# A change to a kernel

A Trainium2 kernel in raw Bass. Each change is traced through the code before it is run; then its result is given, and at the end why.

## The inputs

From the reference program:

~~~python
kernel_name = 'mk_seq_postln_d1_jaxref_r8_4b2c8f'
~~~

The reference program's inputs, by name, type and shape:

~~~text
L0_attn_hidden: float32 [4, 1024, 128]
L0_attn_norm1_w: float32 [128]
L0_attn_norm2_w: float32 [128]
L0_attn_g_wq: float32 [128, 128]
L0_attn_g_kv_down: float32 [128, 32]
L0_attn_g_k_up: float32 [32, 32]
L0_attn_g_v_up: float32 [32, 32]
L0_attn_g_wo: float32 [128, 128]
L0_attn_l_wq: float32 [128, 128]
L0_attn_l_wk: float32 [128, 32]
L0_attn_l_wv: float32 [128, 32]
L0_attn_l_wo: float32 [128, 128]
L0_ffn_sg_w: float32 [256, 128]
L0_ffn_su_w: float32 [256, 128]
L0_ffn_sd_w: float32 [128, 256]
L0_ffn_router_w: float32 [8, 128]
L0_ffn_routing_bias: float32 [8]
L0_ffn_wg: float32 [8, 256, 128]
L0_ffn_wu: float32 [8, 256, 128]
L0_ffn_wd: float32 [8, 128, 256]
~~~

## The kernel

This version passes the check below. Parts that the changes do not touch are left out, as marked.

~~~python
from contextlib import ExitStack
import concourse.bass as bass
from concourse import mybir
F32 = mybir.dt.float32
U32 = mybir.dt.uint32
F16 = mybir.dt.float16
ALU = mybir.AluOpType
ACT = mybir.ActivationFunctionType
AX = mybir.AxisListType
P = 128
D = 128
HEADS, GROUPS, HD = 16, 4, 8
REP = HEADS // GROUPS
B, S = 4, 1024
TPB = S // P
TILES = B * TPB
WINDOW = 32
CT = 4
CN = CT * P
CHUNKS = TILES // CT
QK = (HEADS + GROUPS) * HD
KV = GROUPS * HD
PROJ = QK + KV
VW = 32
# ... lines 25 to 31 stand in the diff
    return steps.index(name) + 1
LAYERS = 2
SLOT_COLS = 2 * BANK
RING_SLOTS, PROB_SLOTS = 2, 6
SIDES = 2
LAG, SHUT_LAG, BAND_LAG, MASK_AT = 2, 4, 4, 2
KEYS = 32
BLOCKS_OF_KEYS = S // KEYS
GAIN = 2.0 ** 11
PARTS = 2
QUARTERS = PARTS * PARTS
TURNED = REP + 1
# ... lines 44 to 50 stand in the diff
SHARE_FIRST = (0, SHARE_TILES[0])
SHARE_BLOCKS = tuple(2 * n + EXPERTS for n in SHARE_TILES)
# ... lines 53 to 72 stand in the diff
CHUNK_ORDER = [(0, 0, 0), (0, 0, 1), (0, 1, 0), (0, 1, 1), (1, 0, 0), (0, 2, 0), (1, 0, 1), (0, 2, 1),
               (1, 1, 0), (0, 3, 0), (1, 1, 1), (0, 3, 1), (1, 2, 0), (1, 2, 1), (1, 3, 0), (1, 3, 1)]
PREPARE = [(0, "square"), (2, "sum"), (3, "invert"), (4, "refine"), (5, "scale"), (8, "turn_tokens"),
# ... lines 76 to 81 left out
SIDE_MOVES = {"turn_tokens": "move_tokens", "project": "rotate", "turn_values": "move_values", "turn_parts": "move_parts",
              "route_turn": "route_move", "route_logits": "route_bias", "choose_rank": "choose"}
# ... lines 84 to 90 stand in the diff
        self.engine, self.steps, self.semaphore, self.value = engine, steps, semaphore, value
    def __call__(self, name, instruction, *operands):
        before = self.value(nth(self.steps, name) - 1)
        if not isinstance(before, int) or before:
            self.engine.wait_ge(self.semaphore, before)
        instruction(*operands).then_inc(self.semaphore, 1)
def picked(part, name):
    return nth(P_DVE[part], name)
def choice_tiles(sb):
    most, blocks = max(SHARE_TILES), max(SHARE_BLOCKS)
    v = {n: sb(f"route_{n}", [P, most, EXPERTS]) for n in
         ("prob", "is_", "place", "pick1", "others", "pick2", "picks", "slot")}
    v["logits"] = [sb(f"route_logits{part}", [P, SHARE_TILES[part], EXPERTS]) for part in range(SHARES)]
    v.update({n: sb(f"tops_{n}", [P, most]) for n in ("top1", "first", "top2", "total", "slot1", "slot2")})
# ... lines 105 to 111 stand in the diff
    tiles, blocks, first_block = SHARE_TILES[part], SHARE_BLOCKS[part], SHARE_BLOCK[part]
    wide = lambda ap: ap.unsqueeze(2).to_broadcast([P, tiles, EXPERTS])
    per_tile = lambda ap: ap[:].unsqueeze(1).to_broadcast([P, tiles, EXPERTS])
    of_part = slice(SHARE_FIRST[part], SHARE_FIRST[part] + tiles)
    logit = v["logits"][part][:]
    prob, is_, place, pick1, others, pick2, picks, slot = (
# ... lines 118 to 128 stand in the diff
        step("top1", dve.tensor_reduce, top1, prob, AX.X, ALU.max)
    if stage == "first":
# ... lines 131 to 136 stand in the diff
        step("top2", dve.tensor_reduce, top2, others, AX.X, ALU.max)
        step("is2", dve.tensor_tensor, is_, others, wide(top2), ALU.is_equal)
        step("place2", dve.tensor_tensor, place, is_, per_tile(rank), ALU.mult)
    if stage == "third":
        step("first2", dve.tensor_reduce, first, place, AX.X, ALU.max)
        step("pick2", dve.tensor_tensor, pick2, place, wide(first), ALU.is_equal)
        step("picks", dve.tensor_tensor, picks, pick1, pick2, ALU.add)
    if stage == "totals":
        step("totals", dve.tensor_copy, scan[0][:, SCAN:SCAN + tiles, :], ranked[1])
# ... lines 146 to 151 left out
        step("over", dve.tensor_tensor, over,
             scanned[:, SCAN + tiles - 1, :].unsqueeze(2).to_broadcast([P, EXPERTS, tiles]),
             st["multiples"][:, 0:tiles].unsqueeze(1).to_broadcast([P, EXPERTS, tiles]), ALU.is_gt)
        step("blocks", dve.tensor_reduce, v["blocks"][:], over, AX.X, ALU.add)
    if stage == "ends":
        step("ends", dve.tensor_copy, ends[0][:, 4:], v["blocks"][:])
# ... lines 158 to 161 left out
        step("base", dve.tensor_scalar, v["base"][:], ends[1][:, 3:3 + EXPERTS], float(P),
             float(first_block * P), ALU.mult, ALU.add)
# ... lines 164 to 167 left out
        step("slot1", dve.tensor_reduce, slot1, is_, AX.X, ALU.add)
        step("chosen2", dve.tensor_tensor, is_, slot, pick2, ALU.mult)
        step("slot2", dve.tensor_reduce, slot2, is_, AX.X, ALU.add)
    if stage == "slot2":
        step("index1", dve.tensor_copy, index[:, of_part, 0], slot1)
        step("index2", dve.tensor_copy, index[:, of_part, 1], slot2)
    if stage == "past":
        step("past", dve.tensor_tensor, past,
             st["numbers"][:, 0:blocks].unsqueeze(2).to_broadcast([P, blocks, EXPERTS]),
             ends[1][:, 4:].unsqueeze(1).to_broadcast([P, blocks, EXPERTS]), ALU.is_ge)
        step("expert", dve.tensor_reduce, expert, past, AX.X, ALU.add)
        step("weights_at", dve.tensor_scalar, expert, expert, float(EXPERTS - 1), 1.0, ALU.min, ALU.add)
        step("table", dve.tensor_scalar, table[:, first_block:first_block + blocks], expert, float(WEIGHTS), None, ALU.mult)
# ... lines 181 to 188 stand in the diff
    def add_local(bank):
        nonlocal step
# ... lines 191 to 210 left out
def attention_layers(nc, st):
    x, ident, ident_half, band, select = (st[k] for k in ("x", "ident", "ident_half", "band", "select"))
    order, banks = slot_order()
# ... lines 214 to 218 left out
    for n, (tile, kt, pair, step) in enumerate(order):
# ... lines 220 to 229 left out
    tiles = list(last_step)
    tiles.sort(key=last_step.get)
# ... lines 232 to 236 left out
    slots = [(position[tile], kt, pair) for tile, kt, pair, _ in order]
# ... lines 238 to 261 left out
    before = {}
    for q in sorted(range(QTILES), key=first_weighed.get):
        before[q] = next((p for p in sorted(range(QTILES), key=first_weighed.get, reverse=True)
                          if bank_of[p] == bank_of[q] and first_weighed[p] < first_weighed[q]), None)
# ... lines 266 to 272 left out
        for chunk, start in zip(CHUNK_ORDER, starts):
# ... lines 274 to 302 left out
    for chunk, start in zip(CHUNK_ORDER, starts):
# ... lines 304 to 316 left out
    with ExitStack() as ctx:
        def sb(name, shape, dt=F32):
            return ctx.enter_context(nc.sbuf_tensor(name, shape, dt))
        def ps(name, shape, dt=F32):
            return ctx.enter_context(nc.psum_tensor(name, shape, dt))
        def sem(name):
            return ctx.enter_context(nc.semaphore(name))
        def two(name, shape, dt=F32):
            return [sb(f"{name}{p}", shape, dt) for p in range(2)]
        qs, ks, kd, va, vd = (st[k] for k in ("qs", "ks", "kd", "va", "vd"))
        prob = sb("prob", [P, PROB_SLOTS * SLOT_COLS])
# ... lines 328 to 362 left out
        choice, half = st["choice"], st["half"]
# ... lines 364 to 367 left out
        squared, summed, logged, inverted = (sem(n) for n in ("squared", "summed", "logged", "inverted"))
# ... lines 369 to 374 left out
        rows_cleared = sem("rows_cleared")
        r_loaded, r_dve, r_powered, r_turned, r_moved, r_logits, route_made = (
            sem(n) for n in ("r_loaded", "r_dve", "r_powered", "r_turned", "r_moved", "r_logits",
                             "route_made"))
        p_dve, p_exped, p_ranked = (sem(n) for n in ("p_dve", "p_exped", "p_ranked"))
# ... lines 380 to 383 left out
        def after(engine, semaphore, value):
            if value > 0:
                engine.wait_ge(semaphore, value)
# ... lines 387 to 417 left out
        @block.sync
        def _(sp):
# ... lines 420 to 432 stand in the diff
            sp.wait_ge(rows_cleared, 16)
        @block.gpsimd
        def _(pool):
# ... lines 436 to 448 left out
            def scale(chunk, k):
                pool.wait_ge(summed, SUM * (k + 1))
# ... lines 451 to 454 left out
            def add(chunk, k):
# ... lines 456 to 490 left out
            def make_band():
# ... lines 492 to 494 left out
                for n in range(2):
                    for g in range(GROUPS):
                        rows = half_band[g * KEYS:(g + 1) * KEYS, :]
                        pool.affine_select(out=rows, in_=rows, compare_op=ALU.is_ge, fill=0.0,
                                           base=n * (WINDOW - 1), pattern=[[-1 if n else 1, 2 * KEYS]],
# ... lines 500 to 526 left out
            def make_route():
                pool.memset(half[:], -0.5).then_inc(route_made, 1)
                pool.memset(st["ones"][:], 1.0).then_inc(route_made, 1)
                pool.memset(st["earlier"][:], 1.0).then_inc(route_made, 1)
# ... lines 531 to 536 stand in the diff
                pool.wait_ge(route_made, ROUTE_MADE)
            def route_power(chunk, k):
                pool.wait_ge(r_dve, route_value(k, "var_eps"))
                pool.tensor_tensor(r_rstd[:], r_rstd[:], half[:], ALU.pow).then_inc(r_powered, 1)
                issued(r_powered, k + 1)
# ... lines 542 to 552 stand in the diff
                if s in shut_at:
                    shut_later(shut_at[s])
# ... lines 555 to 566 left out
        def _(act):
            def invert(chunk, k):
                act.wait_ge(summed, SUM * k + 2)
# ... lines 570 to 598 left out
        def _(dve):
# ... lines 600 to 654 left out
            def move_values(chunk, k):
# ... lines 656 to 661 left out
                blocks = vd[b % 2][:, c * CN // KEYS:(c + 1) * CN // KEYS, :].rearrange("p (t b) m -> p b t m", b=4)
                for g in range(GROUPS):
                    rows = slice(g * KEYS, (g + 1) * KEYS)
# ... lines 665 to 671 left out
            def normalise(chunk, k):
# ... lines 673 to 675 left out
                dve.tensor_tensor(heads(sqh[:]), heads(roped[:]),
                                  hi[:].unsqueeze(2).to_broadcast([P, CT * QK // HD, HD]),
                                  ALU.mult).then_inc(norm, 1)
# ... lines 679 to 685 left out
            def move_parts(chunk, k, j):
                layer, b, c = chunk
                dve.wait_ge(turned, turn_value(k, j))
                if b >= QUERY_BATCHES and not layer:
                    dve.wait_ge(scored, batch_scored(b - QUERY_BATCHES))
                if j == TURNS - 1:
                    if layer:
                        after(dve, keys_out, GROUPS * local_number[chunk])
# ... lines 694 to 701 stand in the diff
                dve.wait_ge(weighed, tile_weighed[q])
                after(dve, heads_ready, q)
                dve.transpose(sums[:].rearrange("p r b v -> p (r b v)"), ps_v[bank_of[q]][:].rearrange("p r q -> p (r q)")
                              ).then_inc(sums_turned, 1)
            def heads_of(q):
# ... lines 707 to 710 left out
                dve.tensor_tensor(on[:].rearrange("p b r d -> p r b d"), sums[:, :, :, 0:HD],
                                  rden[:].unsqueeze(3).to_broadcast([P, REP, P // VW, HD]),
                                  ALU.mult).then_inc(heads_ready, 1)
# ... lines 714 to 716 left out
            def add_tokens(q):
# ... lines 718 to 720 left out
                dve.tensor_tensor(tile, tile, ps_v[bank_of[q]][:, 1:2, :], ALU.add).then_inc(added, 1)
# ... lines 722 to 743 left out
                route_step(k)("sum", dve.tensor_tensor, of, of, r_in[:], ALU.add)
# ... lines 745 to 779 left out
        def _(pe):
# ... lines 781 to 869 left out
            def weigh(w):
# ... lines 871 to 887 left out
                if layer:
                    blocks = key_blocks(qt)
                    for m, (kb, at_query, width, at_col) in enumerate(blocks):
                        last = pe.matmul(bank[:, :, at_query:at_query + width], vd[b % 2][:, kb, :],
# ... lines 892 to 895 left out
                for g in range(GROUPS):
                    last = pe.matmul(bank[g * VW:(g + 1) * VW, :, :], va[b % VALUE_BATCHES][:, kt, g, :],
                                     probs_at(n + g // 2, g % 2 * BANK, BANK).rearrange("p (r q) -> p r q", q=P),
                                     start=w == firsts[q], stop=w == lasts[q])
                last.then_inc(weighed, 1)
# ... lines 901 to 914 left out
PAIRS = BLOCKS // 2
SHARE_PAIRS = tuple(n // 2 for n in SHARE_BLOCKS)
RING = 4
GROUP = 4
# ... lines 919 to 944 stand in the diff
    with ExitStack() as ctx:
        def sb(name, shape, dt=F32):
            return ctx.enter_context(nc.sbuf_tensor(name, shape, dt))
        def ps(name, shape, dt=F32):
            return ctx.enter_context(nc.psum_tensor(name, shape, dt))
        def sem(name):
            return ctx.enter_context(nc.semaphore(name))
# ... lines 952 to 970 stand in the diff
        ps_x = ps("ps_x", [P, CT, P])
        ps_r = ps("ps_r", [P, 3, SHARE_TILES[1], EXPERTS])
# ... lines 973 to 988 stand in the diff
        def part_of(m):
            return int(m >= SHARE_PAIRS[0])
        def chunk(c):
            return slice(c * CT, (c + 1) * CT)
        def routed(n):
            return SEQUENCE[n][0] == "routed"
# ... lines 995 to 1002 left out
        TURNED = sorted(TURN_AT, key=TURN_AT.get)
        block = ctx.enter_context(nc.Block())
# ... lines 1005 to 1015 stand in the diff
        def _(pool):
            def late_power():
                pool.wait_ge(l_dve, nth(LATE_STEPS, "var_eps"))
                pool.tensor_tensor(rstd[CHUNKS][:], rstd[CHUNKS][:], st["half"][:], ALU.pow).then_inc(l_rstd, 1)
            def dispatch():
                pool.wait_ge(p_dve, picked(1, "index2"))
                for t in range(SHARE_FIRST[1], TILES):
                    for k in range(2):
# ... lines 1024 to 1051 stand in the diff
                act.wait_ge(gates, n + 1)
                after(act, hiddens, n - 1)
                act.activation(gated[n % 2][:], gate(n), ACT.Silu).then_inc(silus, 1)
            def move_rows(m):
                act.wait_ge(rows_turned, m + 1)
                after(act, gates, ROUTED_AT[m] - 1)
                act.activation(rows_t[m % 2][:], ps_x[:, 0:2, :], ACT.Copy).then_inc(rows_moved, 1)
            def move_tokens(c):
                act.wait_ge(tokens_turned, TURNED.index(c) + 1)
                act.activation(tokens_t[:, chunk(c), :], ps_x[:], ACT.Copy).then_inc(tokens_moved, 1)
            def move_hidden(n):
# ... lines 1063 to 1072 stand in the diff
                              ).then_inc(out_stored[f % 2], 16)
            def normed(f):
                act.wait_ge(f_dve[f], nth(END, "shift"))
# ... lines 1076 to 1080 left out
            for step in STEPS:
                if step < len(SEQUENCE):
                    silu(step)
                    if step + 1 < len(SEQUENCE) and routed(step + 1):
# ... lines 1085 to 1092 stand in the diff
                    act.wait_ge(l_dve, nth(LATE_STEPS, "logit"))
                    act.activation(choice["logits"][1][:], choice["logits"][1][:], ACT.Exp, scale=-1.0).then_inc(p_exped, 1)
                for f in [f for f, when in END_AT.items() if when + END_STEPS == step]:
# ... lines 1096 to 1098 left out
        def _(dve):
# ... lines 1100 to 1103 left out
            def each(step, name, instruction, *operands):
                for t in range(CT):
                    step(f"{name}{t}", instruction, *(o(t) if callable(o) else o for o in operands))
# ... lines 1107 to 1113 left out
            def multiply(n):
# ... lines 1115 to 1121 left out
                dve.tensor_tensor(to, up(n), gated[n % 2][:], ALU.mult).then_inc(hiddens, 1)
            def move_y(n):
# ... lines 1124 to 1150 stand in the diff
            norm(step, x[:, late, :], CHUNKS)
            dve.wait_ge(l_rstd, 1)
# ... lines 1153 to 1158 stand in the diff
                if n == LATE_AT + 1:
                    dve.wait_ge(l_logits, 1)
# ... lines 1161 to 1170 left out
                for f in [f for f, when in END_AT.items() if when == n]:
                    dve.wait_ge(y_out, SHARED_AT[2 * f + 1] + 1)
                    norm(end_step(f), acc[:, chunk(f), :], f)
                for f in [f for f, when in END_AT.items() if when + END_STEPS - 1 == n]:
                    dve.wait_ge(f_rstd, powers.index(f) + 1)
# ... lines 1176 to 1178 left out
        def _(pe):
            ahead = [[pe.alloc_register(f"ahead{s}_{k}") for k in range(2 * GROUP)] for s in range(2)]
            weights_at, side_moved = {}, {}
# ... lines 1182 to 1184 left out
            def load_weights(m):
                part = part_of(m)
                if part and m - GROUP < SHARE_PAIRS[0]:
                    pe.wait_ge(p_dve, picked(1, "table"))
                of = ahead[m // GROUP % 2]
# ... lines 1190 to 1192 left out
            def gate_up(n):
# ... lines 1194 to 1196 left out
                else:
                    pe.wait_ge(tokens_moved, TURNED.index(2 * m // CT) + 1)
                after(pe, hiddens, n - 1)
                if kind == "routed":
                    for t, e in enumerate(weights_at[m]):
                        last = pe.matmul(ps_gu[n % 2][:, t, :], rows_t[m % 2][:, t, :], weights[:, bass.ds(e, 2 * FF)],
                                         start=True, stop=True)
                else:
                    for f in range(2 * FF // P):
                        last = pe.matmul(ps_gu[n % 2][:, f // 2, f % 2 * 2 * P:(f % 2 + 1) * 2 * P],
                                         weights[:, f * P:(f + 1) * P], tokens_t[:, 2 * m:2 * m + 2, :], start=True, stop=True)
                last.then_inc(gates, 1)
            def turn_hidden(n):
                pe.wait_ge(hiddens, n + 1)
                after(pe, h_moved, SEQUENCE[n][1])
                for t in range(2):
                    for f in range(2):
                        last = pe.transpose(ps_h[:, f, t, :], hidden[n % 2][:, t, f * P:(f + 1) * P], ident[:])
                last.then_inc(h_turned, 1)
            def turn_rows(m):
                pe.wait_ge(rows_loaded[m % RING], 16 * (m // RING + 1))
# ... lines 1218 to 1224 stand in the diff
                side_moved["tokens"] = (tokens_moved, TURNED.index(c) + 1)
                for t in range(CT):
                    last = pe.transpose(ps_x[:, t, :], x[:, c * CT + t, :], ident[:])
                last.then_inc(tokens_turned, 1)
            def down(n):
# ... lines 1230 to 1235 left out
                for t in range(2):
                    for f in range(2):
                        at_col = 2 * FF + f * D
                        of = weights[:, bass.ds(weights_at[m][t] + at_col, D)] if kind == "routed" else \
                            weights[:, at_col:at_col + D]
                        last = pe.matmul(ps_y[:, t, :], hidden_t[n % 2][:, f, t, :], of, start=f == 0, stop=f == 1)
                last.then_inc(downs, 1)
# ... lines 1243 to 1249 stand in the diff
                    pe.matmul(ps_r[:, 2], st["ones"][:], picks, start=True, stop=True).then_inc(p_ranked, 1)
                if n < len(SEQUENCE):
# ... lines 1252 to 1258 left out
                if n == LATE_AT + 1:
                    pe.wait_ge(tokens_moved, 1)
                    for t in range(CT):
                        last = pe.matmul(ps_r[:, 0, t, :], tokens_t[:, LATE * CT + t, :], st["w_router"][:], start=True,
                                         stop=True)
                    last.then_inc(l_logits, 1)
                for c in turned_at(n):
                    if c == LATE:
                        pe.wait_ge(l_dve, nth(LATE_STEPS, f"token{CT - 1}"))
# ... lines 1268 to 1270 left out
def setup_phase(nc, ins, st):
    with ExitStack() as ctx:
# ... lines 1273 to 1275 left out
        loaded, latent_loaded, made, folded = (
            ctx.enter_context(nc.semaphore(n)) for n in ("loaded", "latent_loaded", "made", "folded"))
        block = ctx.enter_context(nc.Block())
        first = [
# ... lines 1280 to 1285 left out
        second = [
# ... lines 1287 to 1293 left out
        def _(sp):
            sp.dma_start(down_t[:], ins["g_kv_down_t"]).then_inc(latent_loaded, 16)
            sp.dma_start(up[:], ins["g_kv_up"]).then_inc(latent_loaded, 16)
            sp.dma_start(st["x"][:, 0:TPB, :], st["hidden_tiles"][:, 0:TPB, :]).then_inc(st["x_loaded"][0], 16)
            for to, of in second:
                sp.dma_start(to, of).then_inc(st["local_loaded"], 16)
        @block.scalar
        def _(act):
            for to, of in first:
                act.dma_start(to, of).then_inc(loaded, 16)
# ... lines 1304 to 1319 stand in the diff
            pe.matmul(ps_w[:], down_t[:], up[:], start=True, stop=True).then_inc(folded, 1)
        @block.vector
        def _(dve):
            dve.wait_ge(folded, 1)
            dve.tensor_copy(st["wall"][0][:, D:PROJ], ps_w[:]).then_inc(folded, 1)
            dve.wait_ge(folded, 2)
def program(nc, ins, out):
    with ExitStack() as ctx:
# ... lines 1328 to 1334 stand in the diff
            "select": sb("select", [P, 4, GROUPS, KEYS]),
            "wall": [sb(f"wall{n}", [P, PROJ]) for n in range(2)],
# ... lines 1337 to 1341 left out
        st.update(
            weights=sb("weights", [P, (1 + EXPERTS) * WEIGHTS]),
# ... lines 1344 to 1353 stand in the diff
        with ExitStack() as both:
            st.update(
                qs=[both.enter_context(nc.sbuf_tensor(f"qs{b}", [P, REP, S], F16)) for b in range(QUERY_BATCHES)],
                ks=[both.enter_context(nc.sbuf_tensor(f"ks{b}", [P, S], F16)) for b in range(QUERY_BATCHES)],
# ... lines 1358 to 1364 stand in the diff
def rotary(base):
    import numpy as np
# ... lines 1367 to 1369 left out
    return np.repeat(cos, 2, axis=1), np.stack([-sin, sin], axis=-1).reshape(S, HD)
def kernel(**inputs):
# ... lines 1372 to 1377 left out
    def by_turn(wq):
        return wq.reshape(D, GROUPS, REP, HD).transpose(0, 2, 1, 3).reshape(D, HEADS * HD)
# ... lines 1380 to 1385 stand in the diff
        "g_kv_up": np.concatenate([a["g_k_up"], a["g_v_up"]], axis=1), "g_wo": a["g_wo"],
        "l_wqkv": np.concatenate([by_turn(a["l_wq"]), a["l_wk"], a["l_wv"]], axis=1), "l_wo": a["l_wo"],
        "cos_g": cos_g, "sin_g": sin_g, "cos_l": cos_l, "sin_l": sin_l,
        "weights": np.concatenate([slices(a["sg_w"], a["wg"]), slices(a["su_w"], a["wu"]),
                                   down.reshape(P, 1 + EXPERTS, -1)], axis=2).reshape(D, -1),
# ... lines 1391 to 1396 stand in the diff
    nc = bacc.Bacc("TRN2", target_bir_lowering=False, num_devices=1)
    ins = {k[3:]: nc.dram_tensor(k, v.shape, mybir.dt.from_np(v.dtype), kind="ExternalInput").ap()
# ... lines 1399 to 1402 left out
~~~

## The check

Each version is built for the chip and then run in the instruction-level simulator with its race detector on. The run must end, and the outputs must be finite and agree with the reference within bounds. A version can fail by a data race, a semaphore race, a deadlock, NaN or inf, wrong values, a read of memory that it has not written, or a refusal by the build. The simulator fills memory that was never written with NaN and refuses most reads of bytes that still belong to an earlier tile.

## Change 1, to the kernel above

~~~diff
--- before.py
+++ after.py
@@ -25,7 +25,7 @@
 EXPERTS, FF = 8, 256
 UNITS = (1 + EXPERTS) * FF // P
 WEIGHTS = 2 * FF + FF // P * D
-EXPERT_LOADS, LOCAL_LOADS = 6, 5
+EXPERT_LOADS, LOCAL_LOADS = 7, 5
 RMS_EPS, LN_EPS = 1e-6, 1e-5
 BANK = 512
 def nth(steps, name):
@@ -44,7 +44,7 @@
 TURNS = 3
 LOCAL_STEPS = 2
 POST = 3
-VALUE_BATCHES, QUERY_BATCHES, ZEROS_IN = 3, 3, 2
+VALUE_BATCHES, QUERY_BATCHES = 3, 3
 SHARES = 2
 SHARE_CHUNKS = (4, 4)
 SHARE_TILES = tuple(CT * n for n in SHARE_CHUNKS)
@@ -53,20 +53,22 @@
 SHARE_BLOCK = (0, SHARE_BLOCKS[0])
 BLOCKS = sum(SHARE_BLOCKS)
 LATE = CHUNKS - 1
+TO_ROW, FIRST_EXPERT, GAIN, WEIGHT = range(D, D + 4)
+ROW = D + 4
 SCAN = 16
 SHIFTS = tuple(tuple(2 ** n for n in range(6) if 2 ** n < tiles) for tiles in SHARE_TILES)
 ROUTE = [(0, "route_add"), (1, "route_stats"), (2, "route_moments"), (4, "route_power"), (8, "route_token"), (10, "route_turn"), (12, "route_move"), (14, "route_logits"), (15, "route_bias")]
 CHOOSE = [(17, "choose_exp"), (18, "choose", "prob"), (19, "choose", "first"), (20, "choose", "second"),
-          (21, "choose", "third"), (23, "choose_rank"), (24, "choose", "totals"), (25, "choose", "scan"),
+          (21, "choose", "third"), (22, "choose", "weights"), (23, "choose_rank"), (24, "choose", "totals"), (25, "choose", "scan"),
           (26, "choose", "blocks"), (27, "choose", "ends"), (28, "choose", "slots"), (29, "choose", "slot1"),
-          (30, "choose", "slot2"), (31, "choose", "past"), (32, "choose", "weights")]
+          (30, "choose", "slot2"), (31, "choose", "past")]
 SEND = [(32 + i * 3 // 2, "send", i) for i in range(2 * SHARE_TILES[0])]
 ROUTE_AT = {0: 172, 1: 188, 2: 210, 3: 0, 4: 0, 5: 0, 6: 344}
-P_DVE = [["one_plus", "prob", "top1", "is1", "place1", "first1", "pick1", "others",
-         "top2", "is2", "place2", "first2", "pick2", "picks",
+P_DVE = [["one_plus", "prob", "top1", "is1", "place1", "first1", "mark", "pick1", "others",
+         "top2", "is2", "place2", "first2", "pick2", "picks", "total", "inverse", "weight2", "gain", "weight1",
          "totals", "earlier", *(f"scan{n}" for n in SHIFTS[part]), "over", "blocks", "ends", "ends1", "ends2",
          "ends4", "base", "slot", "slot_start", "chosen1", "slot1", "chosen2", "slot2",
-         "index1", "index2", "past", "expert", "weights_at", "table", "total", "inverse", "weight1", "weight2"] for part in range(SHARES)]
+         "index1", "index2", "past", "expert", "weights_at", "table"] for part in range(SHARES)]
 LOCAL_OFFSETS = {3: [2], 4: [2], 5: [2, 6], 6: [2, 6], 7: [2, 6]}
 LOCAL_INSIDE = {(b, qt): offsets for b in range(1, B) for qt, offsets in LOCAL_OFFSETS.items()} | {(B - 1, TPB - 1): [2, 6, 10, 14]}
 PAUSES = {(1, 3, CT): 38}
@@ -84,7 +86,7 @@
 SPACING = 14
 FIRST_STARTS = (-37, -16)
 CLEAR_VALUES_AT, BAND_AT, CLEAR_BLOCKS_AT = {-31: 1, -20: 2}, 1, {4: 0, 12: 1}
-ROUTE_CONSTANTS_AT, ROUTE_MADE = 20, 8
+ROUTE_CONSTANTS_AT, ROUTE_MADE = 20, 9
 BAND_STEPS, CLEARS = 17, 2 + GROUPS
 class Steps:
     def __init__(self, engine, steps, semaphore, value):
@@ -105,7 +107,7 @@
     v["scan"] = [sb(f"scan{p}", [P, SCAN + most, EXPERTS]) for p in range(2)]
     v["ends"] = [sb(f"ends{p}", [P, 4 + EXPERTS]) for p in range(2)]
     v.update(over=sb("over", [P, EXPERTS, most]), base=sb("base", [P, EXPERTS]), blocks=sb("blocks", [P, EXPERTS]),
-             past=sb("past", [P, blocks, EXPERTS]), expert=sb("expert", [P, blocks]))
+             past=sb("past", [P, blocks, EXPERTS]), expert=sb("expert", [P, BLOCKS]))
     return v
 def choose(dve, st, v, part, p_dve, ranked, stage):
     step = Steps(dve, P_DVE[part], p_dve, lambda n: n)
@@ -118,11 +120,10 @@
         v[n][:, 0:tiles, :] for n in ("prob", "is_", "place", "pick1", "others", "pick2", "picks", "slot"))
     top1, first, top2, total, slot1, slot2 = (
         v[n][:, 0:tiles] for n in ("top1", "first", "top2", "total", "slot1", "slot2"))
-    tops = (top1, top2)
     scan, ends, rank = v["scan"], v["ends"], st["rank"]
     scanned = scan[len(SHIFTS[part]) % 2]
-    past, expert, over = v["past"][:, 0:blocks, :], v["expert"][:, 0:blocks], v["over"][:, :, 0:tiles]
-    index, weight, table = st["index"], st["weight"], st["table"]
+    past, expert, over = v["past"][:, 0:blocks, :], v["expert"][:, first_block:first_block + blocks], v["over"][:, :, 0:tiles]
+    index, marked, table = st["index"], st["marked"], st["table"]
     if stage == "prob":
         step("one_plus", dve.tensor_scalar, logit, logit, 1.0, None, ALU.add)
         step("prob", dve.reciprocal, prob, logit)
@@ -131,6 +132,8 @@
         step("is1", dve.tensor_tensor, is_, prob, wide(top1), ALU.is_equal)
         step("place1", dve.tensor_tensor, place, is_, per_tile(rank), ALU.mult)
         step("first1", dve.tensor_reduce, first, place, AX.X, ALU.max)
+        step("mark", dve.tensor_scalar, marked[:, of_part, FIRST_EXPERT], first, -1.0, float(EXPERTS + 1), ALU.mult,
+             ALU.add)
         step("pick1", dve.tensor_tensor, pick1, place, wide(first), ALU.is_equal)
     if stage == "second":
         step("others", dve.scalar_tensor_tensor, others, pick1, -4.0, prob, ALU.mult, ALU.add)
@@ -181,8 +184,9 @@
     if stage == "weights":
         step("total", dve.tensor_tensor, total, top1, top2, ALU.add)
         step("inverse", dve.reciprocal, total, total)
-        for n in range(2):
-            step(f"weight{n + 1}", dve.tensor_tensor, weight[:, of_part, n], tops[n], total, ALU.mult)
+        step("weight2", dve.tensor_tensor, marked[:, of_part, WEIGHT], top2, total, ALU.mult)
+        step("gain", dve.tensor_tensor, top1, top1, top2, ALU.subtract)
+        step("weight1", dve.tensor_tensor, marked[:, of_part, GAIN], top1, total, ALU.mult)
 def slot_order():
     order, step, local = [], 0, iter((1, b, qt) for b in range(B) for qt in range(TPB))
     banks = {}
@@ -420,13 +424,11 @@
             for b in range(1, B):
                 of = slice(b * TPB, (b + 1) * TPB)
                 sp.dma_start(x[:, of, :], st["hidden_tiles"][:, of, :]).then_inc(st["x_loaded"][b], 16)
-            for name in ("weights", "w_router", "bias", "rank", "multiples", "numbers"):
+            for name in ("weights", "w_router", "bias", "rank", "multiples", "numbers", "ids"):
                 source = st["expert_ins"][name]
                 sp.dma_start(st[name][:], source if len(source.shape) > 1 else source.partition_broadcast(P)
                              ).then_inc(st["experts_loaded"], 16)
-            clear = st["x_rows"].rearrange("(p n) d -> p (n d)", p=P).rearrange("p (a n) -> p a n", n=D)
-            sp.dma_start(clear, st["zeros"].unsqueeze(1).to_broadcast([P, clear.shape[1], D])
-                         ).then_inc(rows_cleared, 16)
+            sp.dma_start(st["x_rows"], st["expert_ins"]["blank"]).then_inc(rows_cleared, 16)
             for k, chunk in enumerate(ROUTED):
                 after(sp, r_dve, route_value(k - 1, "sum"))
                 sp.dma_start(r_in[:], st["hidden_tiles"][:, tiles_of(chunk), :]).then_inc(r_loaded, 16)
@@ -531,6 +533,8 @@
                 for p in range(2):
                     pool.memset(choice["scan"][p][:], 0.0).then_inc(route_made, 1)
                     pool.memset(choice["ends"][p][:], 0.0).then_inc(route_made, 1)
+                pool.wait_ge(st["experts_loaded"], 16 * EXPERT_LOADS)
+                pool.tensor_copy(st["marked"][:, :, TO_ROW], st["ids"][:]).then_inc(route_made, 1)
                 pool.wait_ge(route_made, ROUTE_MADE - 1)
                 pool.affine_select(out=st["earlier"][:], in_=st["earlier"][:], compare_op=ALU.is_gt, fill=0.0, base=0,
                                    pattern=[[1, P]], channel_multiplier=-1).then_inc(route_made, 1)
@@ -542,11 +546,12 @@
             def send(chunk, k, i):
                 if i == 0:
                     pool.wait_ge(rows_cleared, 16)
+                    pool.wait_ge(route_made, ROUTE_MADE)
                     pool.wait_ge(p_dve, picked(0, "index2"))
                     pool.wait_ge(r_dve, route_value(k, TOKEN))
                 t, n = i // 2, i % 2
                 pool.indirect_dma_start(
-                    st["x_rows"], bass.IndirectOffsetOnAxis(ap=st["index"][:, t, n:n + 1], axis=0), x[:, t, :], None
+                    st["x_rows"], bass.IndirectOffsetOnAxis(ap=st["index"][:, t, n:n + 1], axis=0), st["marked"][:, t, :], None
                 ).then_inc(st["dispatched"], 16)
                 sent[0] = 16 * (i + 1)
             def attend(s):
@@ -694,8 +699,6 @@
                     to = k_rows[:] if layer else ks[b % QUERY_BATCHES][:, c * CN:(c + 1) * CN]
                     dve.tensor_copy(to, side_keys(chunk)).then_inc(parts_out, 1)
                     return
-                if b == ZEROS_IN:
-                    dve.wait_ge(rows_cleared, 16)
                 first = c * CN + j * 2 * P
                 dve.tensor_copy(qs[b % QUERY_BATCHES][:, :, first:first + 2 * P], side_parts(chunk, j)).then_inc(parts_out, 1)
             def turn_sums(q):
@@ -919,26 +922,23 @@
 SEQUENCE = [("routed", m) for m in range(PAIRS)] + [("shared", j) for j in range(TILES // 2)]
 ROUTED_AT = {m: n for n, (kind, m) in enumerate(SEQUENCE) if kind == "routed"}
 SHARED_AT = {j: n for n, (kind, j) in enumerate(SEQUENCE) if kind == "shared"}
-LATE_AT = 1
-PICK_AT = {"prob": 4, "first": 4, "second": 5, "third": 5, "totals": 6, "scan": 6, "blocks": 7, "ends": 7, "slots": 7,
-           "slot1": 8, "slot2": 8, "past": 9, "weights": 9}
+LATE_AT = 0
+PICK_AT = {"prob": 2, "first": 2, "second": 2, "third": 3, "weights": 3, "totals": 4, "scan": 4, "blocks": 4, "ends": 4,
+           "slots": 5, "slot1": 5, "slot2": 5, "past": 6}
 TURN_AT = {c: SHARED_AT[c * CT // 2] - 3 for c in range(LATE)} | {LATE: LATE_AT}
-GATHERED_AT = {0: 27, 1: 30, 2: 33, 3: 36, 4: 47, 5: 50, 6: 54, 7: 57}
+GATHERED_AT = {0: 32, 1: 34, 2: 36, 3: 38, 4: 47, 5: 49, 6: 52, 7: 57}
 END_AT = {f: max(SHARED_AT[2 * f + 1] + 2, GATHERED_AT[f]) for f in range(CHUNKS)}
-END_STEPS = 4
-POOL_ORDER = ([("gather", f, t) for f in range(4) for t in range(CT)]
-              + [("gather", 4, 0), ("gather", 4, 1), ("gather", 4, 2), ("gather", 4, 3), ("power", 0),
-                 ("gather", 5, 0), ("gather", 5, 1), ("power", 1), ("gather", 5, 2), ("gather", 5, 3), ("power", 2),
-                 ("gather", 6, 0), ("gather", 6, 1), ("power", 3), ("gather", 6, 2), ("gather", 6, 3), ("power", 4),
-                 ("gather", 7, 0), ("gather", 7, 1), ("power", 5), ("gather", 7, 2), ("gather", 7, 3), ("power", 6),
-                 ("power", 7)])
+END_STEPS = 2
+FINALS_AFTER = 33
+BEFORE_SEND = 5
 LAST = 2
 STEPS = range(0, len(SEQUENCE) + 7)
 def expert_phase(nc, ins, out, st):
     x, ident, weights, choice = (st[k] for k in ("x", "ident", "weights", "choice"))
-    index, weight, table, x_rows, dispatched = (st[k] for k in ("index", "weight", "table", "x_rows", "dispatched"))
+    index, table, x_rows, dispatched = (st[k] for k in ("index", "table", "x_rows", "dispatched"))
     late = slice(LATE * CT, CHUNKS * CT)
-    END = ([f"weighted{t}" for t in range(CT)] + [f"summed{t}" for t in range(CT)] + [f"stats{t}" for t in range(CT)]
+    MARKS = ["is_first", "to_row", "gain", "weight"]
+    END = (["first", "second"] + [f"stats{t}" for t in range(CT)]
            + [f"moments{t}" for t in range(CT)] + ["var_eps", "shift"])
     LATE_STEPS = (["sum"] + [f"stats{t}" for t in range(CT)] + [f"moments{t}" for t in range(CT)]
                   + ["var_eps"] + [f"token{t}" for t in range(CT)] + ["logit"])
@@ -952,19 +952,21 @@
         x_in = sb("x_in", [P, CT, D])
         tokens_t = sb("tokens_t", [P, TILES, P])
         acc = sb("acc", [P, TILES, D])
-        rows = [sb(f"rows{p}", [P, 2, D]) for p in range(RING)]
+        rows = [sb(f"rows{p}", [P, 2, ROW]) for p in range(RING)]
         rows_t = [sb(f"rows_t{p}", [P, 2, P]) for p in range(2)]
         gated = [sb(f"gated{p}", [P, 2, FF]) for p in range(2)]
         hidden = [sb(f"hidden{p}", [P, 2, FF]) for p in range(2)]
         hidden_t = [sb(f"hidden_t{p}", [P, 2, 2, P]) for p in range(2)]
-        y = [sb(f"y{p}", [P, 2, D]) for p in range(RING)]
-        gathered_y = [sb(f"gathered_y{f}", [P, 2, CT, D]) for f in range(CHUNKS)]
+        y = [sb(f"y{m}", [P, 2, D]) for m in range(PAIRS)]
+        to_row, of_weight = sb("to_row", [P, PAIRS, 2], U32), sb("of_weight", [P, PAIRS, 2])
+        is_first = sb("is_first", [P, 2])
+        chosen_y = [sb(f"chosen_y{f}", [P, CT, 2, D]) for f in range(CHUNKS)]
         result = [sb(f"result{p}", [P, CT, D]) for p in range(2)]
         stats = [sb(f"stats{f}", [P, CT, 6]) for f in range(CHUNKS + 1)]
         moments = [sb(f"moments{f}", [P, CT, 2]) for f in range(CHUNKS + 1)]
         rstd = [sb(f"rstd{f}", [P, CT]) for f in range(CHUNKS + 1)]
         shift = [sb(f"shift{f}", [P, CT]) for f in range(CHUNKS)]
-        y_rows = nc.dram_tensor("y_rows", [BLOCKS * P, D], F32).ap()
+        y_rows = nc.dram_tensor("y_rows", [2 * TILES * P + BLOCKS * P, D], F32).ap()
         ps_gu = [ps(f"ps_gu{p}", [P, 2, 2 * FF]) for p in range(2)]
         ps_h = ps("ps_h", [P, 2, 2, P])
         ps_y = ps("ps_y", [P, 2, D])
@@ -973,16 +975,18 @@
         x_loaded, l_dve, l_rstd, l_turned, l_moved, l_logits = (
             sem(n) for n in ("x_loaded", "l_dve", "l_rstd", "l_turned", "l_moved", "l_logits"))
         p_dve, p_exped, p_ranked = (sem(n) for n in ("p_dve", "p_exped", "p_ranked"))
-        rows_loaded, y_stored = ([sem(f"{n}{p}") for p in range(RING)] for n in ("rows_loaded", "y_stored"))
+        rows_loaded = [sem(f"rows_loaded{p}") for p in range(RING)]
+        marks_read = sem("marks_read")
+        y_sent = [sem(f"y_sent{part}") for part in range(SHARES)]
         rows_turned, rows_moved, tokens_turned, tokens_moved = (
             sem(n) for n in ("rows_turned", "rows_moved", "tokens_turned", "tokens_moved"))
         gates, silus, hiddens, h_turned, h_moved, downs, y_out = (
             sem(n) for n in ("gates", "silus", "hiddens", "h_turned", "h_moved", "downs", "y_out"))
-        gathered = [sem(f"gathered{f}") for f in range(CHUNKS)]
+        chosen = [sem(f"chosen{f}") for f in range(CHUNKS)]
         f_dve = [sem(f"f_dve{f}") for f in range(CHUNKS)]
         f_rstd, f_result, out_stored = sem("f_rstd"), sem("f_result"), [sem(f"out_stored{p}") for p in range(2)]
         results = sorted(END_AT, key=END_AT.get)
-        powers = [order[1] for order in POOL_ORDER if order[0] == "power"]
+        powers = results
         def after(engine, semaphore, value):
             if value > 0:
                 engine.wait_ge(semaphore, value)
@@ -1005,11 +1009,20 @@
         @block.sync
         def _(sp):
             sp.dma_start(x_in[:], st["hidden_tiles"][:, late, :]).then_inc(x_loaded, 16)
+            def load_chosen(part):
+                sp.wait_ge(y_sent[part], 16 * SHARE_BLOCKS[part])
+                for f in range(part * SHARE_CHUNKS[0], sum(SHARE_CHUNKS[:part + 1])):
+                    of = y_rows[2 * f * CN:2 * (f + 1) * CN, :].rearrange("(t p k) d -> p t k d", p=P, k=2)
+                    sp.dma_start(chosen_y[f][:], of).then_inc(chosen[f], 16)
             for m in range(PAIRS):
                 sp.wait_ge(dispatched, 16 * 2 * (SHARE_TILES[0] if part_of(m) == 0 else TILES))
                 after(sp, rows_turned, m - RING + 1)
+                after(sp, marks_read, len(MARKS) * (m - RING + 1))
                 sp.dma_start(rows[m % RING][:], x_rows[2 * m * P:2 * (m + 1) * P, :].rearrange("(t p) d -> p t d", p=P)
                              ).then_inc(rows_loaded[m % RING], 16)
+                if m == FINALS_AFTER:
+                    load_chosen(0)
+            load_chosen(1)
             for p in range(2):
                 sp.wait_ge(out_stored[p], 16 * CHUNKS // 2)
         @block.gpsimd
@@ -1024,28 +1037,22 @@
                         pool.indirect_dma_start(
                             x_rows, bass.IndirectOffsetOnAxis(ap=index[:, t, k:k + 1], axis=0), x[:, t, :], None
                         ).then_inc(dispatched, 16)
-            def gather(f, t):
-                part = int(f >= SHARE_CHUNKS[0])
-                if f in (0, SHARE_CHUNKS[0]) and t == 0:
-                    for p in range(RING):
-                        stored = sum(SHARE_PAIRS[:part + 1])
-                        pool.wait_ge(y_stored[p], 16 * len(range(p, stored, RING)))
-                written = y_rows[0:sum(SHARE_BLOCKS[:part + 1]) * P, :]
-                for k in range(2):
+            def send_y(m):
+                pool.wait_ge(y_out, ROUTED_AT[m] + 1)
+                for t in range(2):
                     pool.indirect_dma_start(
-                        gathered_y[f][:, k, t, :], None, written,
-                        bass.IndirectOffsetOnAxis(ap=index[:, f * CT + t, k:k + 1], axis=0)
-                    ).then_inc(gathered[f], 16)
+                        y_rows, bass.IndirectOffsetOnAxis(ap=to_row[:, m, t:t + 1], axis=0), y[m][:, t, :], None
+                    ).then_inc(y_sent[part_of(m)], 16)
             def power(f):
                 pool.wait_ge(f_dve[f], nth(END, "var_eps"))
                 pool.tensor_tensor(rstd[f][:], rstd[f][:], st["half"][:], ALU.pow).then_inc(f_rstd, 1)
             late_power()
-            dispatch()
-            for what, *of in POOL_ORDER:
-                if what == "gather":
-                    gather(*of)
-                else:
-                    power(*of)
+            for m in range(PAIRS):
+                if m == BEFORE_SEND:
+                    dispatch()
+                send_y(m)
+            for f in results:
+                power(f)
         @block.scalar
         def _(act):
             def silu(n):
@@ -1063,10 +1070,6 @@
                 act.wait_ge(h_turned, SEQUENCE[n][1] + 1)
                 after(act, downs, n - 1)
                 act.activation(hidden_t[n % 2][:], ps_h[:], ACT.Copy).then_inc(h_moved, 1)
-            def store_y(m):
-                act.wait_ge(y_out, ROUTED_AT[m] + 1)
-                act.dma_start(y_rows[2 * m * P:2 * (m + 1) * P, :].rearrange("(t p) d -> p t d", p=P), y[m % RING][:]
-                              ).then_inc(y_stored[m % RING], 16)
             def store_result(f):
                 act.wait_ge(f_result, CT * (results.index(f) + 1))
                 act.dma_start(out.rearrange("b (t p) d -> p (b t) d", p=P)[:, chunk(f), :], result[f % 2][:]
@@ -1085,8 +1088,6 @@
                         move_rows(SEQUENCE[step + 1][1])
                 if 0 <= step - 1 < len(SEQUENCE) and routed(step - 1):
                     move_hidden(step - 1)
-                if 0 <= step - 3 < len(SEQUENCE) and routed(step - 3):
-                    store_y(SEQUENCE[step - 3][1])
                 for c in turned_at(step):
                     move_tokens(c)
                 if step == LATE_AT + 2:
@@ -1124,27 +1125,39 @@
                 dve.wait_ge(downs, n + 1)
                 kind, m = SEQUENCE[n]
                 if kind == "routed":
-                    after(dve, y_stored[m % RING], m // RING * 16)
-                    dve.tensor_copy(y[m % RING][:], ps_y[:]).then_inc(y_out, 1)
+                    dve.wait_ge(marks_read, len(MARKS) * (m + 1))
+                    for t in range(2):
+                        last = dve.tensor_scalar(y[m][:, t, :], ps_y[:, t, :], of_weight[:, m, t:t + 1], None, ALU.mult)
+                    last.then_inc(y_out, 1)
                     return
                 c = m * 2 // CT
                 if GATHERED_AT[c] < n + LAST:
-                    dve.wait_ge(f_dve[c], nth(END, f"summed{CT - 1}"))
+                    dve.wait_ge(f_dve[c], nth(END, "second"))
                 base = acc if GATHERED_AT[c] < n + LAST else x
                 pair = slice(2 * m, 2 * m + 2)
                 dve.tensor_tensor(acc[:, pair, :], base[:, pair, :], ps_y[:], ALU.add).then_inc(y_out, 1)
+            def read_marks(m):
+                step = Steps(dve, MARKS, marks_read, lambda n: m * len(MARKS) + n)
+                dve.wait_ge(rows_loaded[m % RING], 16 * (m // RING + 1))
+                if m == SHARE_PAIRS[0]:
+                    dve.wait_ge(p_dve, picked(1, "weights_at"))
+                of = rows[m % RING]
+                step("is_first", dve.tensor_tensor, is_first[:], of[:, :, FIRST_EXPERT],
+                     choice["expert"][:, 2 * m:2 * m + 2], ALU.is_equal)
+                step("to_row", dve.scalar_tensor_tensor, to_row[:, m, :], is_first[:], -1.0, of[:, :, TO_ROW], ALU.mult,
+                     ALU.add)
+                step("gain", dve.tensor_tensor, is_first[:], is_first[:], of[:, :, GAIN], ALU.mult)
+                step("weight", dve.tensor_tensor, of_weight[:, m, :], is_first[:], of[:, :, WEIGHT], ALU.add)
             def combine(f, n):
                 step = end_step(f)
-                dve.wait_ge(gathered[f], 16 * 2 * CT)
+                dve.wait_ge(chosen[f], 16)
                 shared = [SHARED_AT[2 * f + k] for k in range(2)]
                 before = [s for s in shared if s + LAST <= n]
+                assert len(before) in (0, 2), (f, n, shared)
                 after(dve, y_out, max(before, default=-1) + 1)
-                base = [acc if s + LAST <= n else x for s in shared]
-                of = lambda tile, t: tile[:, f * CT + t, :]
-                each(step, "weighted", dve.scalar_tensor_tensor, lambda t: of(acc, t), lambda t: gathered_y[f][:, 0, t, :],
-                     lambda t: weight[:, f * CT + t, 0:1], lambda t: of(base[t // 2], t), ALU.mult, ALU.add)
-                each(step, "summed", dve.scalar_tensor_tensor, lambda t: of(acc, t), lambda t: gathered_y[f][:, 1, t, :],
-                     lambda t: weight[:, f * CT + t, 1:2], lambda t: of(acc, t), ALU.mult, ALU.add)
+                step("first", dve.tensor_tensor, acc[:, chunk(f), :], (acc if before else x)[:, chunk(f), :],
+                     chosen_y[f][:, :, 0, :], ALU.add)
+                step("second", dve.tensor_tensor, acc[:, chunk(f), :], acc[:, chunk(f), :], chosen_y[f][:, :, 1, :], ALU.add)
             step = late_step()
             dve.wait_ge(x_loaded, 16)
             step("sum", dve.tensor_tensor, x[:, late, :], x[:, late, :], x_in[:], ALU.add)
@@ -1153,6 +1166,8 @@
             scale(step, "token", x[:, late, :], x[:, late, :], CHUNKS)
             for n in STEPS:
                 if n < len(SEQUENCE):
+                    if routed(n):
+                        read_marks(SEQUENCE[n][1])
                     multiply(n)
                 if 0 <= n - LAST < len(SEQUENCE):
                     move_y(n - LAST)
@@ -1218,7 +1233,7 @@
                 side_free()
                 side_moved["rows"] = (rows_moved, m + 1)
                 for t in range(2):
-                    last = pe.transpose(ps_x[:, t, :], rows[m % RING][:, t, :], ident[:])
+                    last = pe.transpose(ps_x[:, t, :], rows[m % RING][:, t, 0:D], ident[:])
                 last.then_inc(rows_turned, 1)
             def turn_tokens(c):
                 side_free()
@@ -1243,7 +1258,7 @@
             load_weights(0)
             turn_rows(0)
             for n in STEPS:
-                if n == PICK_AT["totals"]:
+                if n == PICK_AT["weights"] + 1:
                     pe.wait_ge(p_dve, picked(1, "picks"))
                     picks = choice["picks"][:, 0:SHARE_TILES[1], :]
                     pe.matmul(ps_r[:, 1], st["earlier"][:], picks, start=True, stop=True)
@@ -1304,16 +1319,15 @@
             act.wait_ge(loaded, 16 * len(first))
         @block.gpsimd
         def _(pool):
-            pool.memset(st["zeros"], 0.0).then_inc(made, 1)
             for m in ("ident", "ident_half"):
                 pool.memset(st[m][:], 0.0).then_inc(made, 1)
             pool.memset(st["va"][0][:], 0.0).then_inc(made, 1)
-            pool.wait_ge(made, 4)
+            pool.wait_ge(made, 3)
             pool.memset(st["va"][0][:, :, :, HD:HD + 1], 1.0).then_inc(made, 1)
             for m, value in (("ident", 1.0), ("ident_half", 1.0)):
                 pool.affine_select(out=st[m][:], in_=st[m][:], compare_op=ALU.not_equal, fill=value, base=0,
                                    pattern=[[-1, P]], channel_multiplier=1).then_inc(made, 1)
-            pool.wait_ge(made, 7)
+            pool.wait_ge(made, 6)
         @block.tensor
         def _(pe):
             pe.wait_ge(latent_loaded, 32)
@@ -1328,7 +1342,7 @@
         def sb(name, shape, dt=F32):
             return ctx.enter_context(nc.sbuf_tensor(name, shape, dt))
         st = {
-            "x": sb("x", [P, TILES, D]),
+            "marked": sb("marked", [P, TILES, ROW]),
             "ident": sb("ident", [P, P]), "ident_half": sb("ident_half", [P, P], F16),
             "half_band": sb("half_band", [P, 2 * KEYS], F16),
             "band": sb("band", [P, SLOT_COLS], F16),
@@ -1344,10 +1358,10 @@
             multiples=sb("multiples", [P, max(SHARE_TILES)]), numbers=sb("numbers", [P, max(SHARE_BLOCKS)]),
             expert_ins=ins, local_loaded=ctx.enter_context(nc.semaphore("local_loaded")), x_loaded=[ctx.enter_context(nc.semaphore(f"x_in_batch{b}")) for b in range(B)],
             choice=choice_tiles(sb), half=sb("half", [P, CT]),
-            index=sb("index", [P, TILES, 2], U32), weight=sb("weight", [P, TILES, 2]),
+            x=st["marked"][:, :, 0:D], ids=sb("ids", [P, TILES]), index=sb("index", [P, TILES, 2], U32),
             table=sb("table", [P, BLOCKS], U32), earlier=sb("earlier", [P, P]), ones=sb("ones", [P, P]),
             dispatched=ctx.enter_context(nc.semaphore("dispatched")),
-            x_rows=nc.dram_tensor("x_rows", [BLOCKS * P, D], F32).ap(),
+            x_rows=nc.dram_tensor("x_rows", [BLOCKS * P, ROW], F32).ap(),
             w_router=sb("w_router", [P, EXPERTS]), bias=sb("bias", [P, EXPERTS]), rank=sb("rank", [P, EXPERTS]),
             experts_loaded=ctx.enter_context(nc.semaphore("experts_loaded")),
             hidden_tiles=ins["hidden"].rearrange("b (t p) d -> p (b t) d", p=P))
@@ -1358,7 +1372,6 @@
                 kd=[both.enter_context(nc.sbuf_tensor(f"kd{p}", [P, BLOCKS_OF_KEYS, P], F16)) for p in range(2)],
                 va=[both.enter_context(nc.sbuf_tensor(f"va{b}", [P, TPB, GROUPS, VW], F32)) for b in range(VALUE_BATCHES)],
                 vd=[both.enter_context(nc.sbuf_tensor(f"vd{p}", [P, BLOCKS_OF_KEYS, P], F32)) for p in range(2)])
-            st["zeros"] = st["qs"][ZEROS_IN][:, 0, 0:2 * D].bitcast(F32)
             setup_phase(nc, ins, st)
             attention_layers(nc, st)
         expert_phase(nc, ins, out, st)
@@ -1380,6 +1393,9 @@
     def slices(shared, routed):
         return np.concatenate([shared[None], routed]).transpose(2, 0, 1)
     down = np.concatenate([a["sd_w"][None], a["wd"]]).reshape(1 + EXPERTS, D, FF // P, P).transpose(3, 0, 2, 1)
+    rows = np.arange(B * S * 2 + BLOCKS * P).astype(np.float32)
+    blank = np.zeros((BLOCKS * P, ROW), np.float32)
+    blank[:, TO_ROW] = rows[B * S * 2:]
     arrays = {
         "hidden": a["hidden"], "norm1_w": a["norm1_w"], "norm2_w": a["norm2_w"],
         "g_wq": by_turn(a["g_wq"]), "g_kv_down_t": a["g_kv_down"].T,
@@ -1391,6 +1407,7 @@
         "multiples": np.arange(max(SHARE_TILES)).astype(np.float32) * P,
         "numbers": np.arange(max(SHARE_BLOCKS)).astype(np.float32),
         "w_router": a["router_w"].T, "bias": a["routing_bias"],
+        "ids": rows[1:B * S * 2:2].reshape(TILES, P).T, "blank": blank,
         "rank": np.arange(EXPERTS, 0, -1).astype(np.float32),
     }
     arrays = {f"in_{k}": np.ascontiguousarray(v) for k, v in arrays.items()}
~~~

### Trace

1. Hunks in order.
   - Constants: EXPERT_LOADS 7, ZEROS_IN dropped, TO_ROW..WEIGHT = 128..131, ROW = 132, "weights" stage moved, P_DVE reordered, ROUTE_MADE 9.
   - Choice tiles: `expert` becomes [P, BLOCKS]. New writes go to `marked` columns 129, 130 and 131.
   - Sync queue: `ids` load, and `x_rows` filled from `blank`.
   - Pool: `ids` copied into column 128. `send` waits route_made and sends `marked[:, t, :]`.
   - move_parts: the rows_cleared wait goes.
   - Expert schedule: LATE_AT 0, new PICK_AT and GATHERED_AT.
   - Expert tiles: rows [P,2,132], 40 `y` tiles, to_row, of_weight, is_first, chosen_y, and `y_rows` of 18432 rows.
   - Semaphores: marks_read, y_sent, chosen.
   - Queues: load_chosen on sync, send_y on Pool, store_y removed from ScalarE, move_y scales, read_marks and a new combine on VectorE, turn_rows slices 0:D.
   - Setup: zeros removed, made 4→3 and 7→6. `x` becomes a view of `marked`. Host arrays `ids` and `blank` are added.

2. Sizes. SHARE_TILES = (16,16), SHARE_BLOCKS = (40,40), BLOCKS = 80, PAIRS = 40, SHARE_PAIRS = (20,20). In the expert phase `y` grows from 4 to 40 KiB; chosen_y is 8 × 4096 B, as gathered_y was. The large tiles sum to: weights 27648, marked 16896, tokens_t and acc 32768, y 40960, chosen_y 32768, result/gated/hidden/hidden_t 16384, rows 4224, rows_t 2048, x_in 2048, in all 175744 B. The choice tiles add about 10 KiB, and some small tiles follow. The Trainium skill's SBUF page leaves about 208 KiB (212992 B), so roughly 25 KiB remain for those. In attention the growth is only about 0.7 KiB.

3. Setup counts. Three memsets (ident, ident_half, va) give made = 3. One memset and two selects reach 6. Both waits match.

4. Is the zeros wait still needed? `blank` is a DRAM input, so qs no longer holds a DMA source, and removing `dve.wait_ge(rows_cleared, 16)` frees nothing early. `send` still waits rows_cleared 16 before it writes x_rows.

5. route_made. half, ones, earlier, two scans, two ends make 7. The ids copy makes 8, and the wait is for ROUTE_MADE - 1 = 8. The select makes 9. The experts_loaded wait is 16·7 for seven names, so the source of the copy has landed.

6. Mark arithmetic. rank is 8-e, so "mark" gives -(8-e)+9 = e+1. "weights_at" gives min(e,7)+1, the same code, and "table" does not overwrite expert. ids is 2T+1. `is_first` times -1 plus TO_ROW gives 2T for the first choice and 2T+1 for the second. GAIN = (top1-top2)/total and WEIGHT = top2/total add up to the first weight. A blank row has FIRST_EXPERT 0, weights 0 and its own row 8192+r. The arithmetic closes, provided the marks reach x_rows.

7. P_DVE order. first1, mark, pick1, then picks, total, inverse, weight2, gain, weight1, totals. The code issues them in that order. mark reads `first` before first2 rewrites it, and gain changes top1 after its last other reader.

8. Late schedule. PE n=0 turns chunk 7, n=1 makes logits, ScalarE exponentiates at step 2, VectorE does prob at n=2 and third plus weights at n=3, and PE ranks at n=4 after picks. index2 comes at VectorE n=5. Pool does send_y(0..4), then dispatch. send_y(4) needs y_out 5, from VectorE n=6. No cycle.

9. read_marks loop. m=0: rows_loaded[0] ≥ 16, no wait for the first step, marks_read ends at 4. Sync loads m=4 after rows_turned ≥ 1 and marks_read ≥ 4, so slot 0 is free. m=20 waits weights_at, issued at VectorE n=6. m=39 needs rows_loaded[3] ≥ 160. move_y(m) waits 4(m+1), so of_weight is complete, and the two tensor_scalars take one PSUM input each. send_y waits y_out m+1, which is after to_row.

10. Can combine hang? combine's call lies in left-out lines; move_y's test fits a call at GATHERED_AT. For f=0 at n=32 sync must have passed m=33, which wants rows_turned 30 and marks_read 120; both exist by then. y_sent[0] needs 640 = 16·2·20. For f=4 at n=47, y_out 40 comes at n=41. `before` is empty for f=0..6. For f=7 at 57, shared 54 and 55 give both, so the assert holds. Nothing blocks.

11. Who writes the marks for part 1? `send` covers i < 2·16, so tiles 0..15 only, from `st["marked"][:, t, :]`, 132 columns. Tiles 16..31 go out in expert_phase's `dispatch`, whose printed line stays `x_rows, bass.IndirectOffsetOnAxis(ap=index[:, t, k:k + 1], axis=0), x[:, t, :], None`. There `x` is `st["x"]`, now `st["marked"][:, :, 0:D]`, 128 columns. Columns 128..131 of x_rows are therefore not sent for any part 1 token. Could another line fill them? The only other writer is `sp.dma_start(st["x_rows"], st["expert_ins"]["blank"])`, whose marks are FIRST_EXPERT 0, GAIN 0, WEIGHT 0, TO_ROW 8192+row. None does.

12. Following it. For m = 20..39, is_first is 0, of_weight is 0, y[m] is zero, and to_row is 8192+2·m·128+..., always ≥ 8192. For example m=20, t=0 scatters to rows 13312..13439. y_sent[1] still reaches 640, so `load_chosen(1)` proceeds and reads rows 2·f·512 onward for f=4..7, that is 4096..8191. Part 0 tokens wrote 0..4095 and blanks write from 8192. Rows 4096..8191 are never written, so chosen_y[4..7] receive NaN. "first" adds that into acc, and the normalised out of batches 2 and 3 is NaN.

13. Could the build refuse 128 columns against rows of 132? The Trainium skill does not say. The DRAM side already had a different row count from the source in the passing code, so a full shape match is not demanded there. A refusal on the trailing width stays possible.

14. DRAM overlap. load_chosen(0) reads rows 0..4095 while part 1 scatters are in flight to rows ≥ 8192; the bytes are disjoint. Part 0's scatters are all counted at 640 first, which is the full completion count.

15. Weighing. Synchronisation, counts and space hold where printed. The certain fault is dispatch still sending the unmarked rows: half of the chosen rows in y_rows are read unwritten on every schedule. The expected sign is NaN in chosen_y and the output; a build refusal of the narrow source, or a report as an unwritten read, are the alternatives.

Verdict before the run: it produces NaN or inf (chance of passing: 4 in 100).

### Result

The version produced NaN or inf.

~~~text
NonfiniteError: y_rows has 131072 nan elements, 100%
~~~

## Trying a fix

Step 11 found this fault and step 12 its sign: 131072 is 1024 rows times 128 columns, one `load_chosen` read of `y_rows`, 100% unwritten, as for f=4. `dispatch` must send all 132 columns of `marked`, as `send` does; no other printed scatter sends `x`.

~~~diff
--- before.py
+++ after.py
@@ -1036,5 +1036,5 @@
                     for k in range(2):
                         pool.indirect_dma_start(
-                            x_rows, bass.IndirectOffsetOnAxis(ap=index[:, t, k:k + 1], axis=0), x[:, t, :], None
+                            x_rows, bass.IndirectOffsetOnAxis(ap=index[:, t, k:k + 1], axis=0), st["marked"][:, t, :], None
                         ).then_inc(dispatched, 16)
             def send_y(m):
~~~

Tiles 16 to 31 now carry their four marks, so their 8192 scatters fill rows 4096 to 8191 before `y_sent[1]` reaches 640. The wait for `index2` follows `mark`, `weight2` and `weight1`, and the ids copy belongs to the earlier phase, so no new wait is needed. No count or space total changes. The remaining risk is a fault in combining or normalising chunks 4 to 7, which the NaN hid; a pass is likely. Chance of passing: 88 in 100.

The patched version passed the check.

The run confirms the repair in the simulator; the patched version was not run on a chip. It cures the fault with no added order and gives up neither an overlap nor a part of the change. The forecast's "their 8192 scatters" is false: `dispatch` issues 16·2 = 32 scatters, which carry 4096 rows into `x_rows`. Rows 4096 to 8191 of `y_rows` are filled later, by `send_y`. The forecast also drew the remaining risk too narrowly: the failed run ended before any output was compared, so the values of chunks 0 to 3 were untested too.

## Why change 1 failed

A row's destination in `y_rows` is now read from the row itself, so every sender into `x_rows` has to send all 132 columns. Before the change `x` was a full tile of D columns and `x_rows` had D columns too; `gather` found the results through `index`, so a row needed no marks.

By the code a chip would be harmed too: part 1 tokens would take stale DRAM in place of expert outputs. Only the NaN sign belongs to the simulator.

The trace in hindsight. The trace's verdict was right. Step 11 decided it by asking who writes the marks for part 1, and step 12 followed it through. One number is false: step 2's "growth is only about 0.7 KiB" in attention. `marked` adds 512 B, `ids` 128 and `expert` 160, but `weight` leaves with 256, so it is 544 B, about 0.5 KiB. The run stopped at `y_rows`, before step 12's later sign in the output. Step 13's doubt is settled: the build accepted the 128-column source. Steps 8 to 10 rested partly on left-out loops and calls; the pass of the patched version supports them in the simulator. Step 1 lists the new constants but not that their line rebinds `GAIN`, which was `2.0 ** 11`, to 130; no printed line reads the old value, and for the left-out lines only that pass speaks.

To carry over. When a row in DRAM gains extra fields and an old name becomes a narrower view of the new tile, list every sender into that DRAM tensor, in each phase, and check that each sends every field its readers use, or that another write, ordered before the read, supplies it.
